# A change to a kernel

A Trainium2 kernel in Tile. Each change is traced through the code before it is run; then its result is given, and at the end why.

## The inputs

The reference program's inputs, by name, type and shape:

~~~text
L0_attn_x: float32 [16, 256, 128]
L0_attn_ln_g: float32 [128]
L0_attn_ln_b: float32 [128]
L0_attn_w_qkv: float32 [1024, 128]
L0_attn_w_out: float32 [128, 512]
L0_ffn_router_w: float32 [128, 8]
L0_ffn_router_b: float32 [8]
L0_ffn_sw1: float32 [128, 256]
L0_ffn_sb1: float32 [256]
L0_ffn_sw2: float32 [256, 128]
L0_ffn_sb2: float32 [128]
L0_ffn_rw1: float32 [8, 128, 256]
L0_ffn_rb1: float32 [8, 256]
L0_ffn_rw2: float32 [8, 256, 128]
L0_ffn_rb2: float32 [8, 128]
L1_attn_ln_w: float32 [128]
L1_attn_ln_b: float32 [128]
L1_attn_uv_w: float32 [640, 128]
L1_attn_uv_b: float32 [640]
L1_attn_gamma: float32 [2, 128]
L1_attn_beta: float32 [2, 128]
L1_attn_w: float32 [127]
L1_attn_o_w: float32 [128, 256]
L1_attn_o_b: float32 [128]
L1_ffn_gate_w: float32 [32, 128]
L1_ffn_gate_bias: float32 [32]
L1_ffn_expert_gate: float32 [32, 64, 128]
L1_ffn_expert_up: float32 [32, 64, 128]
L1_ffn_expert_down: float32 [32, 128, 64]
L1_ffn_shared_gate: float32 [128, 128]
L1_ffn_shared_up: float32 [128, 128]
L1_ffn_shared_down: float32 [128, 128]
~~~

## The kernel

This version passes the check below.

~~~python
import math
from contextlib import ExitStack
import numpy as np
import concourse.bass as bass
import concourse.tile as tile
from concourse import mybir
from concourse.masks import make_identity
from concourse._compat import with_exitstack
F32 = mybir.dt.float32
I32 = mybir.dt.int32
U32 = mybir.dt.uint32
AF = mybir.ActivationFunctionType
ALU = mybir.AluOpType
AX = mybir.AxisListType
PSUM = bass.MemoryType.PSUM
P = 128
B, N, D = 16, 256, 128
T = B * N
G = 512
NG = T // G
NC = G // P
HEADS, DH = 8, 64
E0, H0 = 8, 256
E1, I1 = 32, 64
NGRP = 4
GE = E1 // NGRP
RT = 256
NT0 = 2 * T // RT + E0 - 1
W0 = 2 * H0 + 2
EPS = 1e-5
NEG = -3.4028234663852886e38
TAKEN = -(2.0 ** 127)
ROUTED = 2.5
VEC = {}
for _n, _k in (("ln_g", 1), ("ln_b", 1), ("sb1", 2), ("sb2", 1), ("ln_w1", 1), ("ln_b1", 1),
               ("ub", 2), ("bb", 1), ("bsb", 1), ("g", 2), ("gs", 2), ("be", 2), ("bes", 2), ("ob", 1)):
    VEC[_n] = (sum(k for _, k in VEC.values()), _k)
NVEC = sum(k for _, k in VEC.values())
@with_exitstack
def two_layers(ctx: ExitStack, tc: tile.TileContext, a: dict, out: bass.AP):
    nc = tc.nc
    x_d = a["x"]
    const = ctx.enter_context(tc.tile_pool(name="const", bufs=1))
    keep = ctx.enter_context(tc.tile_pool(name="keep", bufs=NG))
    small = ctx.enter_context(tc.tile_pool(name="small", bufs=4))
    ps = ctx.enter_context(tc.tile_pool(name="ps", bufs=1, space=PSUM))
    rows = ctx.enter_context(tc.tile_pool(name="rows", bufs=2, space=bass.MemoryType.DRAM))
    banks = {"s": 2, "t": 2, "o": 1, "mm": 3}
    turn = [["mm"], 0]
    def bank(tag, name):
        return ps.tile([P, G], F32, tag=tag, name=name, bufs=banks[tag])
    def mm_tile(name):
        tags, n = turn
        turn[1] += 1
        return bank(tags[n % len(tags)], name)
    def acc_tile(name):
        return bank("t", name)
    def load(name, shape, src=None, eng=None, pool=const):
        t = pool.tile(shape, F32, tag=name, name=name)
        (eng or nc.scalar).dma_start(out=t, in_=a[name] if src is None else src)
        return t
    xs = []
    for g in range(NG):
        xg = const.tile([P, NC, D], F32, tag=f"x{g}", name=f"x{g}")
        xs.append(xg)
    x_r = x_d.rearrange("(g c p) d -> g p c d", p=P, c=NC)
    nc.sync.dma_start(out=xs[0], in_=x_r[0])
    vec = load("vec", [P, NVEC])
    first = ExitStack()
    w_a = first.enter_context(tc.tile_pool(name="w_a", bufs=1))
    wv = load("wv", [P, 512], pool=w_a)
    wqk = load("wqk", [P, 512], pool=w_a)
    wqks = load("wqks", [P, 512], pool=w_a)
    cosq = load("cosq", [P, N], pool=w_a, eng=nc.sync)
    sinq = load("sinq", [P, N], pool=w_a, eng=nc.sync)
    cosk = load("cosk", [P, N], pool=w_a, eng=nc.sync)
    sink = load("sink", [P, N], pool=w_a, eng=nc.sync)
    mask = load("mask", [P, 2, N], pool=w_a, eng=nc.sync)
    wo = load("wo", [P, 4, D], pool=w_a)
    rtw = load("rtw", [P, E0])
    rtb = load("rtb", [P, NC, E0], src=a["rtb"].partition_broadcast(P))
    tie0 = load("tie0", [P, E0 * E0], src=a["tie0"].partition_broadcast(P))
    for g in range(1, NG):
        nc.sync.dma_start(out=xs[g], in_=x_r[g])
    upper = load("upper", [P, P])
    steps = load("steps", [P, T // RT], src=a["steps"].partition_broadcast(P))
    tiles = load("tiles", [P, NT0], src=a["tiles"].partition_broadcast(P))
    sw1 = load("sw1", [P, H0])
    sw2 = load("sw2", [P, 2, D])
    rb2 = load("rb2", [E0, D])
    gtw = load("gtw", [P, E1])
    gtb = load("gtb", [P, NC, E1], src=a["gtb"].partition_broadcast(P))
    tieg = load("tieg", [P, NGRP * NGRP], src=a["tieg"].partition_broadcast(P))
    def col(name, i=0):
        at = VEC[name][0] + i
        return vec[:, at : at + 1]
    ident = const.tile([P, P], F32, tag="ident", name="ident")
    make_identity(nc, ident)
    mhalf = const.tile([P, NC], F32, tag="mhalf", name="mhalf")
    nc.gpsimd.memset(mhalf, -0.5)
    ones = const.tile([P, P], F32, tag="ones", name="ones")
    nc.gpsimd.memset(ones, 1.0)
    xn_all = w_a.tile([P, NG * NC, D], F32, tag="xn_all", name="xn_all")
    r2_all = const.tile([P, NG, NC], F32, tag="r2_all", name="r2_all")
    rk_all = const.tile([P, NG * NC, E0], F32, tag="rk_all", name="rk_all")
    pr_all = const.tile([P, NG * NC, E0], F32, tag="pr_all", name="pr_all")
    w0_all = const.tile([P, NG * NC, E0], F32, tag="w0_all", name="w0_all")
    slot_w = const.tile([P, 2, NG * NC], F32, tag="slot_w", name="slot_w")
    slot_at = const.tile([P, 2, NG * NC], U32, tag="slot_at", name="slot_at")
    tile_off = const.tile([P, NT0], I32, tag="tile_off", name="tile_off")
    x_rows = rows.tile([NT0 * RT, D], F32, tag="x_rows", name="x_rows", bufs=1)
    y_rows = rows.tile([NT0 * RT, D], F32, tag="y_rows", name="y_rows", bufs=1)
    def normalise(dst, src, name):
        st = small.tile([P, NC, 6], F32, tag="bst", name=f"bst_{name}")
        mv = small.tile([P, NC, 2], F32, tag="bmv", name=f"bmv_{name}")
        for c in range(NC):
            nc.vector.bn_stats(out=st[:, c, :], in_=src[:, c, :])
        for c in range(NC):
            nc.vector.bn_aggr(out=mv[:, c, :], in_=st[:, c, :])
        ve = small.tile([P, NC], F32, tag="bve", name=f"bve_{name}")
        nc.vector.tensor_scalar(ve, mv[:, :, 1], EPS, None, ALU.add)
        rs = small.tile([P, NC], F32, tag="brs", name=f"brs_{name}")
        nc.gpsimd.tensor_tensor(rs, ve, mhalf, ALU.pow)
        for c in range(NC):
            nc.vector.tensor_scalar(
                dst[:, c, :], src[:, c, :], mv[:, c, 0:1], rs[:, c : c + 1], ALU.subtract, ALU.mult
            )
        return mv[:, :, 1], rs
    def again(r2, var, rs, name):
        ve = small.tile([P, NC], F32, tag="bve2", name=f"bve2_{name}")
        nc.vector.tensor_tensor(ve, rs, rs, ALU.mult)
        nc.vector.tensor_tensor(ve, ve, var, ALU.mult)
        nc.vector.tensor_scalar(ve, ve, EPS, None, ALU.add)
        nc.gpsimd.tensor_tensor(r2, ve, mhalf, ALU.pow)
    def scaled(dst, src, r2):
        for c in range(NC):
            nc.vector.tensor_scalar(dst[:, c, :], src[:, c, :], r2[:, c : c + 1], None, ALU.mult)
    def transposed(src, name):
        t = mm_tile(name)
        for c in range(NC):
            nc.tensor.transpose(t[:, c * P : (c + 1) * P], src[:, c, :], ident)
        return t
    def weights_transposed(w, n, pool, name):
        t = mm_tile(f"{name}_ps")
        for c in range(NC):
            nc.tensor.transpose(t[:n, c * P : (c + 1) * P], w[:, c, :], ident)
        s = pool.tile([n, G], F32, tag=name, name=name)
        nc.vector.tensor_copy(s, t[:n, :])
        return s
    def stored(wT, n, name):
        d = rows.tile([n, G], F32, tag=f"rows{n}", name=f"rows_{name}")
        nc.sync.dma_start(out=d, in_=wT)
        return d
    def before(rank, v, tie, n, name):
        v_o = v.unsqueeze(2).to_broadcast([P, NC, n, n])
        v_i = v.unsqueeze(3).to_broadcast([P, NC, n, n])
        gt = small.tile([P, NC, n, n], F32, tag=f"gt{n}", name=f"gt_{name}", bufs=2)
        eq = small.tile([P, NC, n, n], F32, tag=f"eq{n}", name=f"eq_{name}", bufs=2)
        nc.vector.tensor_tensor(gt, v_o, v_i, ALU.is_gt)
        nc.vector.tensor_tensor(eq, v_o, v_i, ALU.is_equal)
        nc.vector.tensor_tensor(
            eq.rearrange("p c i j -> p c (i j)"),
            eq.rearrange("p c i j -> p c (i j)"),
            tie.unsqueeze(1).to_broadcast([P, NC, n * n]),
            ALU.mult,
        )
        nc.vector.tensor_tensor(gt, gt, eq, ALU.add)
        nc.vector.tensor_reduce(rank, gt, AX.X, ALU.add)
    def route0(g, xnT):
        ps_r = mm_tile(f"rt_{g}")
        ps_r = ps_r[:, : NC * E0].rearrange("p (c e) -> p c e", e=E0)
        for c in range(NC):
            nc.tensor.matmul(ps_r[:, c, :], xnT[:, c * P : (c + 1) * P], rtw, start=True, stop=True)
        yield
        lg = small.tile([P, NC, E0], F32, tag="lg", name=f"lg_{g}")
        nc.vector.tensor_tensor(lg, ps_r, rtb, ALU.add)
        mx = small.tile([P, NC], F32, tag="rmx", name=f"rmx_{g}")
        nc.vector.tensor_reduce(mx, lg, AX.X, ALU.max)
        nc.vector.tensor_tensor(lg, lg, mx.unsqueeze(2).to_broadcast([P, NC, E0]), ALU.subtract)
        pr = pr_all[:, g * NC : (g + 1) * NC, :]
        nc.scalar.activation(pr, lg, AF.Exp)
        yield
        sm = small.tile([P, NC], F32, tag="rsm", name=f"rsm_{g}")
        nc.vector.tensor_reduce(sm, pr, AX.X, ALU.add)
        nc.vector.reciprocal(sm, sm)
        nc.vector.tensor_tensor(pr, pr, sm.unsqueeze(2).to_broadcast([P, NC, E0]), ALU.mult)
        before(rk_all[:, g * NC : (g + 1) * NC, :], pr, tie0, E0, f"r0_{g}")
        yield
    scattered = []
    def places0(wk):
        nch = NG * NC
        fl = lambda t: t.rearrange("p n e -> p (n e)")
        top, sel = (wk.tile([P, nch, E0], F32, tag=f"m{i}", name=f"m{i}", bufs=1) for i in range(2))
        nc.vector.tensor_scalar(fl(sel), fl(rk_all), 2.0, None, ALU.is_lt)
        nc.vector.tensor_scalar(fl(top), fl(rk_all), 0.0, None, ALU.is_equal)
        nc.vector.tensor_tensor(fl(w0_all), fl(sel), fl(pr_all), ALU.mult)
        yield
        acc = sel
        for i in range(5):
            k = 1 << i
            nxt = wk.tile([P, nch, E0], F32, tag=f"cum{i % 2}", name=f"cum{i}", bufs=1)
            nc.vector.tensor_copy(nxt[:, :k, :], acc[:, :k, :])
            nc.vector.tensor_tensor(nxt[:, k:, :], acc[:, k:, :], acc[:, : nch - k, :], ALU.add)
            acc = nxt
            if i == 2:
                yield
        ex = wk.tile([P, nch, E0], F32, tag="ex", name="ex", bufs=1)
        nc.vector.tensor_tensor(ex, acc, sel, ALU.subtract)
        pos_ps = mm_tile("pos_ps")[:, : nch * E0]
        nc.tensor.matmul(pos_ps, upper, fl(sel), start=True, stop=False)
        nc.tensor.matmul(pos_ps, ones, fl(ex), start=False, stop=True)
        cnt = mm_tile("cnt_ps")[:, :E0]
        nc.tensor.matmul(cnt, ones, acc[:, nch - 1, :], start=True, stop=True)
        yield
        ns = T // RT
        full = wk.tile([P, E0, ns], F32, tag="full", name="full", bufs=1)
        nc.vector.tensor_tensor(
            full, cnt.unsqueeze(2).to_broadcast([P, E0, ns]), steps.unsqueeze(1).to_broadcast([P, E0, ns]), ALU.is_gt
        )
        used = wk.tile([P, E0], F32, tag="used", name="used", bufs=1)
        nc.vector.tensor_reduce(used, full, AX.X, ALU.add)
        low = wk.tile([P, E0, E0], F32, tag="low", name="low", bufs=1)
        nc.vector.tensor_tensor(
            low, used.unsqueeze(1).to_broadcast([P, E0, E0]), tie0.rearrange("p (i j) -> p i j", j=E0), ALU.mult
        )
        begin = wk.tile([P, E0], F32, tag="begin", name="begin", bufs=1)
        nc.vector.tensor_reduce(begin, low, AX.X, ALU.add)
        row0 = wk.tile([P, E0], F32, tag="row0", name="row0", bufs=1)
        nc.vector.tensor_scalar(row0, begin, float(RT), None, ALU.mult)
        pos = wk.tile([P, nch, E0], F32, tag="pos", name="pos", bufs=1)
        nc.vector.tensor_tensor(
            pos, pos_ps.rearrange("p (n e) -> p n e", e=E0), row0.unsqueeze(1).to_broadcast([P, nch, E0]), ALU.add
        )
        yield
        nc.vector.tensor_tensor(fl(sel), fl(sel), fl(top), ALU.subtract)
        for s, m in enumerate((top, sel)):
            at = wk.tile([P, nch, E0], F32, tag="at", name=f"at{s}", bufs=1)
            nc.vector.tensor_tensor(at, m, pos, ALU.mult)
            atr = wk.tile([P, nch], F32, tag="atr", name=f"atr{s}", bufs=1)
            nc.vector.tensor_reduce(atr, at, AX.X, ALU.add)
            nc.vector.tensor_copy(slot_at[:, s, :], atr)
        yield
        for s, m in enumerate((top, sel)):
            nc.vector.tensor_tensor(m, m, pr_all, ALU.mult)
            nc.vector.tensor_reduce(slot_w[:, s, :], m, AX.X, ALU.add)
        yield
        le = wk.tile([P, NT0, E0], F32, tag="le", name="le", bufs=1)
        nc.vector.tensor_tensor(
            le, begin.unsqueeze(1).to_broadcast([P, NT0, E0]), tiles.unsqueeze(2).to_broadcast([P, NT0, E0]), ALU.is_le
        )
        ex_t = wk.tile([P, NT0], F32, tag="ex_t", name="ex_t", bufs=1)
        nc.vector.tensor_reduce(ex_t, le, AX.X, ALU.add)
        nc.vector.tensor_scalar(ex_t, ex_t, -1.0, None, ALU.add)
        off = wk.tile([P, NT0], F32, tag="off", name="off", bufs=1)
        nc.vector.tensor_scalar(off, ex_t, float(P), None, ALU.mult)
        nc.vector.tensor_copy(tile_off, off)
        yield
    def scatter0(n):
        for s in range(2):
            ins = nc.gpsimd.indirect_dma_start(
                out=x_rows, out_offset=bass.IndirectOffsetOnAxis(ap=slot_at[:, s, n : n + 1], axis=0),
                in_=xn_all[:, n, :], in_offset=None, bounds_check=NT0 * RT - 1, oob_is_err=True,
            )
            if scattered:
                tc.declare_no_dep(ins.ins, group="places", reason="no two of them write the same row")
            tc.add_to_no_dep_group("places", ins.ins)
            scattered.append(ins)
    yTs, xnTs = [], []
    with first as pa:
        wk = pa.enter_context(tc.tile_pool(name="wkA", bufs=2))
        def routed(g):
            xn = xn_all[:, g * NC : (g + 1) * NC, :]
            again(r2_all[:, g, :], *normalise(xn, xs[g], f"a{g}"), f"b{g}")
            yield
            t = transposed(xn, f"xnT_{g}")
            xnT = keep.tile([P, G], F32, tag="xnT", name=f"xnTs_{g}")
            nc.scalar.copy(xnT, t)
            xnTs.append(xnT)
            yield
            yield from route0(g, xnT)
        xhTs0, vs, oTs, heads = {}, {}, {}, {}
        def prepare(g):
            xh = wk.tile([P, NC, D], F32, tag="xh", name=f"xh_{g}")
            scaled(xh, xn_all[:, g * NC : (g + 1) * NC, :], r2_all[:, g, :])
            yield
            t = transposed(xh, f"xhT_{g}")
            xhT = wk.tile([P, G], F32, tag="xhT", name=f"xhTs_{g}")
            nc.scalar.activation(xhT, t, AF.Identity, bias=col("ln_b"), scale=col("ln_g"))
            xhTs0[g] = xhT
            vs[g] = wk.tile([P, NC, 512], F32, tag="v", name=f"v_{g}")
            yield
        def values(g, c):
            pv = mm_tile(f"pv_{g}_{c}")
            nc.tensor.matmul(pv, xhTs0[g][:, c * P : (c + 1) * P], wv, start=True, stop=True)
            later.append(lambda: nc.scalar.copy(vs[g][:, c, :], pv))
        def over(t):
            return t.unsqueeze(1).to_broadcast([P, 2, N])
        later, turning = [], []
        def rotated(n):
            g, hp = divmod(n, 4)
            h = slice(hp * P, (hp + 1) * P)
            pq = mm_tile(f"pq_{g}_{hp}")
            nc.tensor.matmul(pq, wqk[:, h], xhTs0[g], start=True, stop=True)
            pw = mm_tile(f"pw_{g}_{hp}")
            nc.tensor.matmul(pw, wqks[:, h], xhTs0[g], start=True, stop=True)
            heads[n] = got = []
            def half(what, cs, sn, eng):
                r = wk.tile([P, 2, N], F32, tag=f"rot{what}", name=f"{what}_{g}_{hp}", bufs=3)
                s = wk.tile([P, 2, N], F32, tag="rots", name=f"s{what}_{g}_{hp}", bufs=3)
                nc.vector.tensor_tensor(r, pq.rearrange("p (b n) -> p b n", n=N), over(cs), ALU.mult)
                nc.vector.tensor_tensor(s, pw.rearrange("p (b n) -> p b n", n=N), over(sn), ALU.mult)
                eng.tensor_tensor(r, r, s, ALU.add)
                got.append(r)
            turning.extend((
                lambda: half("q", cosq, sinq, nc.gpsimd), lambda: half("k", cosk, sink, nc.vector)
            ))
        def scores(s):
            q, k = heads[s // 2]
            b = s % 2
            pr = wk.tile([P, 2, 2, N], F32, tag="pr", name=f"p_{s}", bufs=3)
            mx = small.tile([P, 4], F32, tag="amx", name=f"mx_{s}")
            nm = small.tile([P, 4], F32, tag="anm", name=f"nm_{s}")
            sp = [bank("s", f"s_{s}_{h}").rearrange("p (i j) -> p i j", j=N) for h in range(2)]
            for i in range(2):
                for h in range(2):
                    rows = slice(h * DH, (h + 1) * DH)
                    nc.tensor.matmul(
                        sp[h][:, i, :], q[rows, b, i * P : (i + 1) * P], k[rows, b, :], start=True, stop=True
                    )
            for h in range(2):
                for i in range(2):
                    nc.vector.tensor_tensor_reduce(
                        out=pr[:, h, i, :], in0=sp[h][:, i, :], in1=mask[:, i, :], scale=1.0, scalar=NEG,
                        op0=ALU.add, op1=ALU.max, accum_out=mx[:, 2 * h + i : 2 * h + i + 1],
                    )
                nc.vector.tensor_scalar(nm[:, 2 * h : 2 * h + 2], mx[:, 2 * h : 2 * h + 2], -1.0, None, ALU.mult)
            return pr, nm
        def exponentials(s, pr, nm):
            sm = small.tile([P, 4], F32, tag="asm", name=f"sm_{s}")
            for n in range(4):
                row = pr[:, n // 2, n % 2, :]
                nc.scalar.activation(
                    row, row, AF.Exp, bias=nm[:, n : n + 1], scale=1.0, accum_out=sm[:, n : n + 1]
                )
            return sm
        def divided(s, pr, sm):
            nc.vector.reciprocal(sm, sm)
            for n in range(4):
                row = pr[:, n // 2, n % 2, :]
                nc.vector.tensor_scalar(row, row, sm[:, n : n + 1], None, ALU.mult)
        def turned0(s, pr):
            tps = []
            for h in range(2):
                tp = bank("t", f"t_{s}_{h}")
                for j in range(2):
                    for i in range(2):
                        at = j * N + i * P
                        nc.tensor.transpose(tp[:, at : at + P], pr[:, h, i, j * P : (j + 1) * P], ident)
                tps.append(tp)
            return tps
        def evicted(s, tps):
            pT = wk.tile([P, 2, 2, N], F32, tag="pT", name=f"pT_{s}")
            for h in range(2):
                nc.scalar.copy(pT[:, h].rearrange("p j i -> p (j i)"), tps[h])
            return pT
        def attended(s, pT):
            g, (hp, b) = s // 8, divmod(s % 8, 2)
            if s % 8 == 0:
                oTs[g] = wk.tile([P, 4, G], F32, tag="oT", name=f"oT_{g}")
            op = bank("o", f"o_{s}")[:, :N]
            for j in range(2):
                for h in range(2):
                    nc.tensor.matmul(
                        op[h * DH : (h + 1) * DH, :],
                        vs[g][:, 2 * b + j, (2 * hp + h) * DH : (2 * hp + h + 1) * DH],
                        pT[:, h, j, :], start=(j == 0), stop=(j == 1),
                    )
            nc.scalar.copy(oTs[g][:, hp, b * N : (b + 1) * N], op)
        def project(g):
            oT = oTs.pop(g)
            yp = mm_tile(f"y0_{g}")
            for hp in range(4):
                nc.tensor.matmul(yp, wo[:, hp, :], oT[:, hp, :], start=(hp == 0), stop=(hp == 3))
            yT = keep.tile([P, G], F32, tag="yT", name=f"yT_{g}")
            nc.scalar.activation(yT, yp, AF.Identity, bias=col("sb2"))
            yTs.append(yT)
        NS = NG * 8
        sc, pTs, sms = {}, {}, {}
        order = mybir.EngineType
        with tc.manual_schedule(engines={order.PE, order.DVE, order.Activation, order.Pool}):
            routing = {g: routed(g) for g in range(NG)}
            preparing = {g: prepare(g) for g in range(NG)}
            def step(gens, g, n=1):
                if 0 <= g < NG:
                    for _ in range(n):
                        next(gens[g], None)
            step(routing, 0)
            step(preparing, 0, 2)
            rotated(0)
            for f in turning:
                f()
            turning.clear()
            step(routing, 0, 2)
            step(routing, 1)
            step(preparing, 1)
            for c in range(NC):
                values(0, c)
            for f in later:
                f()
            later.clear()
            step(routing, 0, 2)
            step(routing, 1)
            rotated(1)
            for s in range(-2, NS + 1):
                g, r = divmod(s, 8)
                if 0 <= s < NS:
                    tps = turned0(s, sc.pop(s)[0])
                if 0 <= s + 1 < NS:
                    sms[s + 1] = exponentials(s + 1, *sc[s + 1])
                if 0 <= s < NS:
                    pTs[s] = evicted(s, tps)
                for f in later:
                    f()
                later.clear()
                for f in turning:
                    f()
                turning.clear()
                if s < 0:
                    step(routing, 1, 2)
                else:
                    if s % 4 == 0:
                        step(routing, s // 4 + 1)
                    step(routing, s // 4 + 2)
                if s == 24:
                    placing = places0(wk)
                if 24 <= s < 31:
                    next(placing)
                if r == 0:
                    step(preparing, g + 1)
                if s >= 0 and r == 6:
                    step(preparing, g + 2)
                if 0 <= s + 1 < NS:
                    divided(s + 1, sc[s + 1][0], sms.pop(s + 1))
                if s + 2 < NS:
                    sc[s + 2] = scores(s + 2)
                if s >= 1:
                    attended(s - 1, pTs.pop(s - 1))
                if s % 2 and 2 <= (s + 5) // 2 < NS // 2:
                    rotated((s + 5) // 2)
                if s < 0:
                    continue
                if r == 2 and g:
                    project(g - 1)
                if r in (4, 6) and g + 1 < NG:
                    values(g + 1, r - 4)
                    values(g + 1, r - 3)
                if s == 10:
                    zero = w_a.tile([P, 2 * D], F32, tag="zero", name="zero")
                    nc.gpsimd.memset(zero, 0.0)
                    x_r0 = x_rows.rearrange("(t p c) d -> p t (c d)", p=P, c=2)
                    nc.sync.dma_start(out=x_r0, in_=zero.unsqueeze(1).to_broadcast([P, NT0, 2 * D]))
                if 30 <= s < 62:
                    scatter0(s - 30)
            project(NG - 1)
    turn[0] = ["mm", "s", "mm", "o", "mm", "s"]
    late = ctx.enter_context(tc.tile_pool(name="late", bufs=1))
    spread = ctx.enter_context(tc.tile_pool(name="spread", bufs=4))
    uvu = load("uvu", [P, 256], pool=late, eng=nc.sync)
    uvv = load("uvv", [P, 256], pool=late, eng=nc.sync)
    uvb = load("uvb", [P, P], pool=late, eng=nc.sync)
    uvs = load("uvs", [P, P], pool=late, eng=nc.sync)
    vb = load("vb", [P, 256], src=a["vb"].partition_broadcast(P), pool=late, eng=nc.sync)
    cosr = load("cosr", [P, N], pool=late, eng=nc.sync)
    sinr = load("sinr", [P, N], pool=late, eng=nc.sync)
    biasT = load("biasT", [P, 2, N], pool=late, eng=nc.sync)
    ow = load("ow", [P, 2, D], pool=late, eng=nc.sync)
    sg = load("sg", [P, P], pool=late, eng=nc.sync)
    su = load("su", [P, P], pool=late, eng=nc.sync)
    sd = load("sd", [P, D], pool=late, eng=nc.sync)
    with ExitStack() as pb:
        wk = pb.enter_context(tc.tile_pool(name="wkB", bufs=2))
        def shared0(g):
            wT = weights_transposed(w0_all[:, g * NC : (g + 1) * NC], E0, wk, "wT0")
            yp = acc_tile(f"y1_{g}")
            nc.tensor.matmul(yp, rb2, wT, start=True, stop=False)
            for c in range(2):
                hp = mm_tile(f"hs_{g}_{c}")
                nc.tensor.matmul(hp, sw1[:, c * P : (c + 1) * P], xnTs[g], start=True, stop=True)
                h = wk.tile([P, G], F32, tag="hs", name=f"hss_{g}_{c}", bufs=4)
                nc.scalar.activation(h, hp, AF.Gelu, bias=col("sb1", c))
                nc.tensor.matmul(yp, sw2[:, c, :], h, start=False, stop=(c == 1))
            nc.vector.tensor_tensor(yTs[g], yTs[g], yp, ALU.add)
        xr = x_rows.rearrange("(t c p) d -> t p c d", p=P, c=2)
        yr = y_rows.rearrange("(t c p) d -> t p c d", p=P, c=2)
        offs = {}
        def fetched(t):
            if t % 8 == 0:
                n = min(8, NT0 - t)
                got = nc.values_load_multi_w_load_instructions(
                    tile_off[0:1, t : t + n], engines=[mybir.EngineType.SP], min_val=0, max_val=(E0 - 1) * P,
                    skip_runtime_bounds_check_because="a count of comparisons, from 0 to 7, times 128",
                )[1]
                for i in range(n):
                    offs[t + i] = got[i]
            we = wk.tile([P, W0], F32, tag="we", name=f"we_{t}", bufs=6)
            nc.sync.dma_start(out=we, in_=a["ex0"][bass.ds(offs[t], P), :])
            xt = wk.tile([P, 2, D], F32, tag="xt", name=f"xt_{t}", bufs=6)
            ins = nc.sync.dma_start(out=xt, in_=xr[t])
            for sc in scattered:
                tc.add_manual_dep(
                    ins.ins, sc.ins.name, mybir.DependencyInfo(mybir.DependencyClass.Sync, mybir.DependencyReason.DATA),
                    reason="rows from all tokens",
                )
            return we, xt
        def turned(t, we, xt):
            tp = mm_tile(f"xtT_{t}")[:, :RT]
            for c in range(2):
                nc.tensor.transpose(tp[:, c * P : (c + 1) * P], xt[:, c, :], ident)
            xT = wk.tile([P, RT], F32, tag="xT", name=f"xT_{t}", bufs=4)
            nc.vector.tensor_copy(xT, tp)
            return we, xT
        def hidden(t, we, xT):
            hp = mm_tile(f"h0_{t}").rearrange("p (c t) -> p c t", t=RT)
            h = wk.tile([P, 2, RT], F32, tag="h", name=f"h0s_{t}", bufs=4)
            for c in range(2):
                nc.tensor.matmul(hp[:, c, :], we[:, c * P : (c + 1) * P], xT, start=True, stop=True)
            for c in range(2):
                at = 2 * H0 + c
                nc.scalar.activation(h[:, c, :], hp[:, c, :], AF.Gelu, bias=we[:, at : at + 1])
            return we, h
        def down(t, we, h):
            yp = mm_tile(f"yr_{t}")[:, : 2 * D].rearrange("p (c d) -> p c d", d=D)
            for ch in range(2):
                for c in range(2):
                    nc.tensor.matmul(
                        yp[:, ch, :], h[:, c, ch * P : (ch + 1) * P], we[:, H0 + c * D : H0 + (c + 1) * D],
                        start=(c == 0), stop=(c == 1),
                    )
            y = wk.tile([P, 2, D], F32, tag="yt", name=f"yt_{t}", bufs=4)
            nc.vector.tensor_copy(y, yp)
            nc.sync.dma_start(out=yr[t], in_=y)
        shared0(0)
        stage = [fetched, turned, hidden, down]
        at = [0, 4, 5, 6]
        state = {}
        for t in range(NT0 + at[-1]):
            for f, d in zip(stage, at):
                i = t - d
                if 0 <= i < NT0:
                    state[i] = f(i, *state.get(i, ()))
        for g in range(1, NG):
            shared0(g)
        eg = load("eg", [P, E1 // 2, P], pool=late, eng=nc.sync)
        eu = load("eu", [P, E1 // 2, P], pool=late, eng=nc.sync)
        ed = load("ed", [P, E1 // 2, D], pool=late, eng=nc.sync)
    with ExitStack() as pc:
        wk = pc.enter_context(tc.tile_pool(name="wkC", bufs=2))
        xn1Ts, xhTs, scs = {}, {}, {}
        def finish0(g):
            yg = wk.tile([P, NC * 2, D], F32, tag="yg", name=f"yg_{g}", bufs=1)
            for c in range(NC):
                for s in range(2):
                    nc.gpsimd.indirect_dma_start(
                        out=yg[:, 2 * c + s, :], out_offset=None, in_=y_rows,
                        in_offset=bass.IndirectOffsetOnAxis(
                            ap=slot_at[:, s, g * NC + c : g * NC + c + 1], axis=0
                        ),
                        bounds_check=NT0 * RT - 1, oob_is_err=True,
                    )
            yield
            t = transposed(yTs[g].rearrange("p (c t) -> p c t", t=P), f"yt_{g}")
            nc.vector.tensor_tensor(xs[g], xs[g], t.rearrange("p (c d) -> p c d", d=D), ALU.add)
            for c in range(NC):
                for s in range(2):
                    nc.vector.scalar_tensor_tensor(
                        xs[g][:, c, :], yg[:, 2 * c + s, :], slot_w[:, s, g * NC + c : g * NC + c + 1],
                        xs[g][:, c, :], ALU.mult, ALU.add,
                    )
            yield
            xn = wk.tile([P, NC, D], F32, tag="xn", name=f"xn1_{g}")
            r2 = small.tile([P, NC], F32, tag="brs2", name=f"brs2_{g}")
            again(r2, *normalise(xn, xs[g], f"c{g}"), f"d{g}")
            nc.gpsimd.tensor_tensor(xs[g], xs[g], xn, ALU.add)
            t = transposed(xn, f"xn1T_{g}")
            xnT = wk.tile([P, G], F32, tag="xn1T", name=f"xn1Ts_{g}")
            nc.scalar.copy(xnT, t)
            xn1Ts[g] = xnT
            yield
            xh = wk.tile([P, NC, D], F32, tag="xh", name=f"xh1_{g}")
            scaled(xh, xn, r2)
            t = transposed(xh, f"xh1T_{g}")
            xhT = wk.tile([P, G], F32, tag="xh1T", name=f"xh1Ts_{g}")
            nc.scalar.activation(xhT, t, AF.Identity, bias=col("ln_b1"), scale=col("ln_w1"))
            xhTs[g] = xhT
            yield
            gl = mm_tile(f"gl_{g}")
            for c in range(NC):
                nc.tensor.matmul(
                    gl[:, c * E1 : (c + 1) * E1], xnT[:, c * P : (c + 1) * P], gtw, start=True, stop=True
                )
            sc = wk.tile([P, NC, E1], F32, tag="sc", name=f"sc_{g}")
            nc.scalar.activation(sc.rearrange("p c e -> p (c e)"), gl[:, : NC * E1], AF.Sigmoid)
            scs[g] = sc
            yield
        def route1(g):
            sc = scs[g]
            ch = small.tile([P, NC, E1], F32, tag="ch", name=f"ch_{g}")
            nc.vector.tensor_tensor(ch, sc, gtb, ALU.add)
            t8 = small.tile([P, NC * NGRP, 8], F32, tag="t8", name=f"t8_{g}")
            chg = ch.rearrange("p c (q e) -> p (c q) e", e=GE)
            for n in range(NC * NGRP):
                nc.vector.max(out=t8[:, n, :], in_=chg[:, n, :])
            gs = small.tile([P, NC, NGRP], F32, tag="gsum", name=f"gs_{g}")
            nc.vector.tensor_tensor(gs.rearrange("p c q -> p (c q)"), t8[:, :, 0], t8[:, :, 1], ALU.add)
            rk = small.tile([P, NC, NGRP], F32, tag="grk", name=f"grk_{g}")
            before(rk, gs, tieg, NGRP, f"r1_{g}")
            nc.vector.tensor_scalar(rk, rk, 2.0, None, ALU.is_lt)
            nc.vector.tensor_tensor(
                chg, chg, rk.rearrange("p c q -> p (c q)").unsqueeze(2).to_broadcast([P, NC * NGRP, GE]), ALU.mult
            )
            nc.vector.tensor_scalar(ch, ch, 0.0, None, ALU.add)
            m8 = small.tile([P, NC, 8], F32, tag="m8", name=f"m8_{g}")
            rp = small.tile([P, NC, E1], F32, tag="rp", name=f"rp_{g}")
            for c in range(NC):
                nc.vector.max(out=m8[:, c, :], in_=ch[:, c, :])
            for c in range(NC):
                nc.vector.match_replace(
                    out=rp[:, c, :], in_to_replace=m8[:, c, :], in_values=ch[:, c, :], imm_value=TAKEN
                )
            w = small.tile([P, NC, E1], F32, tag="w1", name=f"w1_{g}")
            nc.vector.scalar_tensor_tensor(w, rp, TAKEN, sc, ALU.is_equal, ALU.mult)
            sm = small.tile([P, NC], F32, tag="wsm", name=f"wsm_{g}")
            nc.vector.tensor_reduce(sm, w, AX.X, ALU.add)
            nc.vector.tensor_scalar(sm, sm, 1e-20, None, ALU.add)
            nc.vector.reciprocal(sm, sm)
            nc.vector.tensor_tensor(w, w, sm.unsqueeze(2).to_broadcast([P, NC, E1]), ALU.mult)
            nc.vector.tensor_scalar(w, w, ROUTED, None, ALU.mult)
            d = stored(weights_transposed(w, E1, wk, "wT1"), E1, f"r1_{g}")
            got = []
            pairs = d.rearrange("(n two) t -> two n t", two=2)
            for q in range(E1 // 4):
                bc = spread.tile([P, 2, G], F32, tag="bc", name=f"bc1_{g}_{q}")
                for h in range(2):
                    nc.sync.dma_start(
                        out=bc[h * I1 : (h + 1) * I1],
                        in_=pairs[h, 2 * q : 2 * q + 2, :].partition_broadcast(I1),
                    )
                got.append(bc)
            return got
        def gau(g, zp):
            xhT = xhTs[g]
            u = wk.tile([P, 2, G], F32, tag="u", name=f"u_{g}", bufs=1)
            base = []
            for what, w, b in (("b", uvb, col("bb")), ("s", uvs, col("bsb"))):
                pb_ = mm_tile(f"pb{what}_{g}")
                nc.tensor.matmul(pb_, w, xhT, start=True, stop=True)
                t = wk.tile([P, G], F32, tag=f"base{what}", name=f"base{what}_{g}", bufs=1)
                nc.scalar.activation(t, pb_, AF.Silu, bias=b)
                base.append(t)
            v = wk.tile([P, NC, 256], F32, tag="v1", name=f"v1_{g}")
            for c2 in range(NC // 2):
                pv = mm_tile(f"pv1_{g}_{c2}").rearrange("p (c e) -> p c e", e=256)
                for c in range(2):
                    at = (2 * c2 + c) * P
                    nc.tensor.matmul(pv[:, c, :], xhT[:, at : at + P], uvv, start=True, stop=True)
                vv = v[:, 2 * c2 : 2 * c2 + 2, :]
                nc.vector.tensor_tensor(vv, pv, vb.unsqueeze(1).to_broadcast([P, 2, 256]), ALU.add)
                nc.scalar.activation(vv, vv, AF.Silu)
            for e in range(2):
                pu = mm_tile(f"pu_{g}_{e}")
                nc.tensor.matmul(pu, uvu[:, e * P : (e + 1) * P], xhT, start=True, stop=True)
                nc.scalar.activation(u[:, e, :], pu, AF.Silu, bias=col("ub", e))
            qk = []
            for n in range(2):
                r = wk.tile([P, 2, N], F32, tag=f"r1{n}", name=f"r1{n}_{g}")
                s = wk.tile([P, 2, N], F32, tag="r1s", name=f"r1s{n}_{g}")
                rf, sf = (t.rearrange("p b n -> p (b n)") for t in (r, s))
                nc.vector.tensor_scalar(rf, base[0], col("g", n), col("be", n), ALU.mult, ALU.add)
                nc.vector.tensor_scalar(sf, base[1], col("gs", n), col("bes", n), ALU.mult, ALU.add)
                nc.vector.tensor_tensor(r, r, cosr.unsqueeze(1).to_broadcast([P, 2, N]), ALU.mult)
                nc.gpsimd.tensor_tensor(s, s, sinr.unsqueeze(1).to_broadcast([P, 2, N]), ALU.mult)
                nc.gpsimd.tensor_tensor(r, r, s, ALU.add)
                qk.append(r)
            q, k = qk
            gated = wk.tile([P, 2, G], F32, tag="gated", name=f"gated_{g}")
            yield
            kerns = []
            for b in range(2):
                sp = mm_tile(f"s1_{g}_{b}")
                for j in range(2):
                    nc.tensor.matmul(
                        sp[:, j * N : (j + 1) * N], k[:, b, j * P : (j + 1) * P], q[:, b, :], start=True, stop=True
                    )
                kn = wk.tile([P, 2, N], F32, tag="kn", name=f"kn_{g}_{b}")
                kf = kn.rearrange("p j i -> p (j i)")
                nc.vector.scalar_tensor_tensor(
                    kf, sp, 1.0 / math.sqrt(128.0), biasT.rearrange("p j i -> p (j i)"), ALU.mult, ALU.add
                )
                nc.vector.scalar_tensor_tensor(kf, kf, 0.0, kf, ALU.max, ALU.mult)
                kerns.append(kn)
            yield
            for b in range(2):
                op = mm_tile(f"o1_{g}_{b}").rearrange("p (e i) -> p e i", i=N)
                for e in range(2):
                    for j in range(2):
                        nc.tensor.matmul(
                            op[:, e, :], v[:, 2 * b + j, e * P : (e + 1) * P], kerns[b][:, j, :],
                            start=(j == 0), stop=(j == 1),
                        )
                at = slice(b * N, (b + 1) * N)
                nc.vector.tensor_tensor(gated[:, :, at], op, u[:, :, at], ALU.mult)
            yield
            for e in range(2):
                nc.tensor.matmul(zp, ow[:, e, :], gated[:, e, :], start=False, stop=False)
            yield
        def finish1(g, zp):
            z = wk.tile([P, G], F32, tag="z", name=f"z_{g}", bufs=1)
            nc.scalar.activation(z, zp, AF.Identity, bias=col("ob"))
            t = transposed(z.rearrange("p (c t) -> p c t", t=P), f"zt_{g}")
            o = wk.tile([P, NC, D], F32, tag="o", name=f"out_{g}")
            nc.vector.tensor_tensor(o, xs[g], t.rearrange("p (c d) -> p c d", d=D), ALU.add)
            nc.sync.dma_start(out=out.rearrange("(g c p) d -> g p c d", p=P, c=NC)[g], in_=o)
        last = None
        for _ in finish0(0):
            pass
        wT = None
        for g in range(NG):
            xnT = xn1Ts[g]
            zp = acc_tile(f"z_{g}")
            queue = []
            attention = gau(g, zp)
            if g == 0:
                wT = route1(0)
                next(attention)
                next(attention)
            wT_next = None
            coming = finish0(g + 1) if g + 1 < NG else None
            for n in range(-1, E1 // 2):
                wg, wu, wd = (sg, su, sd) if n < 0 else (eg[:, n, :], eu[:, n, :], ed[:, n, :])
                gp = mm_tile(f"g1_{g}_{n}")
                nc.tensor.matmul(gp, wg, xnT, start=True, stop=True)
                up = mm_tile(f"u1_{g}_{n}")
                nc.tensor.matmul(up, wu, xnT, start=True, stop=True)
                h = wk.tile([P, G], F32, tag="h1", name=f"h1_{g}_{n}", bufs=4)
                nc.scalar.activation(h, gp, AF.Silu)
                nc.vector.tensor_tensor(h, h, up, ALU.mult)
                if n >= 0:
                    nc.vector.tensor_tensor(h, h, wT[n // 2][:, n % 2, :], ALU.mult)
                queue.append((wd, h))
                if len(queue) > 2:
                    w, r = queue.pop(0)
                    nc.tensor.matmul(zp, w, r, start=(n == 1), stop=False)
                if n == 0 and last is not None:
                    finish1(*last)
                if n in (2, 5, 8, 11) and not (g == 0 and n < 8):
                    next(attention)
                if n in (-1, 3, 4, 6, 7) and coming is not None:
                    next(coming)
                if n == 9 and g + 1 < NG:
                    wT_next = route1(g + 1)
            for w, r in queue:
                nc.tensor.matmul(zp, w, r, start=False, stop=(r is queue[-1][1]))
            wT = wT_next
            last = (g, zp)
        finish1(*last)
def _tables():
    f = np.float32
    c = {}
    inv = (f(1.0) / (10000.0 ** (np.arange(0, DH, 2) / DH)).astype(f)).astype(f)
    t = np.arange(3 * P, dtype=f)
    ang = (t[:, None] * inv[None, :]).astype(f).astype(np.float64)
    sbase = (np.arange(0, DH, 2) + 0.4 * DH) / (1.4 * DH)
    scale = sbase[None, :] ** ((t[:, None] - 192.0) / 64.0)
    def rows(m):
        return np.ascontiguousarray(np.tile(m.T, (4, 1)).astype(f))
    sign = np.repeat([-1.0, 1.0, -1.0, 1.0], 32)[:, None].astype(f)
    q, k = slice(P, 3 * P), slice(0, 2 * P)
    c["cosq"] = rows(np.cos(ang[q]) * scale[q] * DH ** -0.5)
    c["sinq"] = rows(np.sin(ang[q]) * scale[q] * DH ** -0.5) * sign
    c["cosk"] = rows(np.cos(ang[k]) / scale[k])
    c["sink"] = rows(np.sin(ang[k]) / scale[k]) * sign
    i, j = np.arange(N)[:, None], np.arange(N)[None, :]
    m = np.where(np.abs(i - j) > P, f(NEG), f(0)).astype(f)
    c["mask"] = m.reshape(2, P, N).transpose(1, 0, 2)
    inv = (10000.0 ** (np.arange(64) / 64)).astype(f)
    ang = (np.arange(N, dtype=f)[:, None] * inv[None, :]).astype(f).astype(np.float64)
    c["cosr"] = np.tile(np.cos(ang).T, (2, 1)).astype(f)
    c["sinr"] = np.concatenate([-np.sin(ang).T, np.sin(ang).T]).astype(f)
    c["upper"] = np.triu(np.ones((P, P), f), 1)
    c["steps"], c["tiles"] = np.arange(T // RT, dtype=f) * RT, np.arange(NT0, dtype=f)
    for name, n in (("tie0", E0), ("tieg", NGRP)):
        c[name] = np.tril(np.ones((n, n), f), -1).reshape(-1)
    return {n: np.ascontiguousarray(v, dtype=f) for n, v in c.items()}
def _laid_out(v):
    d = {}
    d["x"] = v["L0_attn_x"].reshape(T, D)
    qk, vv = v["L0_attn_w_qkv"][:512], v["L0_attn_w_qkv"][512:]
    d["wqk"] = qk.T
    d["wqks"] = qk.reshape(HEADS, 2, 32, D)[:, ::-1].reshape(512, D).T
    d["wv"] = vv.T
    d["wo"] = v["L0_attn_w_out"].T.reshape(4, P, D).transpose(1, 0, 2)
    d["rtw"] = v["L0_ffn_router_w"]
    d["rtb"] = np.tile(v["L0_ffn_router_b"], (NC, 1))
    d["sw1"] = v["L0_ffn_sw1"]
    d["sw2"] = v["L0_ffn_sw2"].reshape(2, P, D).transpose(1, 0, 2)
    d["ex0"] = np.concatenate([
        v["L0_ffn_rw1"], v["L0_ffn_rw2"].reshape(E0, 2, P, D).transpose(0, 2, 1, 3).reshape(E0, P, H0),
        v["L0_ffn_rb1"].reshape(E0, 2, P).transpose(0, 2, 1)], axis=2).reshape(E0 * P, W0)
    d["rb2"] = v["L0_ffn_rb2"]
    uw, ub = v["L1_attn_uv_w"], v["L1_attn_uv_b"]
    def swap(m):
        return np.concatenate([m[64:], m[:64]])
    d["uvu"], d["uvv"] = uw[:256].T, uw[256:512].T
    d["uvb"], d["uvs"] = uw[512:].T, swap(uw[512:]).T
    d["vb"] = ub[256:512]
    w = v["L1_attn_w"]
    diagonals = np.concatenate([np.repeat(w[:1], 65), w, w, np.repeat(w[126:], 192)])
    toeplitz = np.lib.stride_tricks.sliding_window_view(diagonals[::-1], N)[::-1]
    d["biasT"] = toeplitz.reshape(2, P, N).transpose(1, 0, 2)
    d["ow"] = v["L1_attn_o_w"].T.reshape(2, P, D).transpose(1, 0, 2)
    d["gtw"] = v["L1_ffn_gate_w"].T
    d["gtb"] = np.tile(v["L1_ffn_gate_bias"], (NC, 1))
    for n, src in (("eg", "expert_gate"), ("eu", "expert_up")):
        d[n] = v["L1_ffn_" + src].reshape(E1 // 2, P, D).transpose(2, 0, 1)
    d["ed"] = v["L1_ffn_expert_down"].reshape(E1 // 2, 2, D, I1).transpose(1, 3, 0, 2).reshape(P, E1 // 2, D)
    d["sg"], d["su"] = v["L1_ffn_shared_gate"].T, v["L1_ffn_shared_up"].T
    d["sd"] = v["L1_ffn_shared_down"].T
    ga, be = v["L1_attn_gamma"], v["L1_attn_beta"]
    cols = {
        "ln_g": v["L0_attn_ln_g"], "ln_b": v["L0_attn_ln_b"], "sb1": v["L0_ffn_sb1"].reshape(2, P),
        "sb2": v["L0_ffn_sb2"], "ln_w1": v["L1_attn_ln_w"],
        "ln_b1": v["L1_attn_ln_b"], "ub": ub[:256].reshape(2, P), "bb": ub[512:], "bsb": swap(ub[512:]),
        "g": ga, "gs": np.stack([swap(r) for r in ga]), "be": be, "bes": np.stack([swap(r) for r in be]),
        "ob": v["L1_attn_o_b"],
    }
    d["vec"] = np.concatenate([cols[n].reshape(-1, P) for n in VEC]).T
    return {n: np.ascontiguousarray(m) for n, m in d.items()}
def kernel(**inputs):
    import concourse.bacc as _bacc
    from concourse.bass_utils import run_bass_kernel_spmd as _run
    arrays = {**_laid_out({n: np.asarray(m) for n, m in inputs.items()}), **_tables()}
    nc = _bacc.Bacc("TRN2", target_bir_lowering=False, num_devices=1)
    given, args = {}, {}
    for name, m in arrays.items():
        given[f"in_{name}_dram"] = m
        args[name] = nc.dram_tensor(f"in_{name}_dram", m.shape, mybir.dt.from_np(m.dtype), kind="ExternalInput").ap()
    got = nc.dram_tensor("out_0_dram", (T, D), F32, kind="ExternalOutput").ap()
    with tile.TileContext(nc) as tc:
        two_layers(tc, args, got)
    r = _run(nc, [given], core_ids=[0])
    return r.results[0]["out_0_dram"].reshape(B, N, D)
~~~

## The check

Each version is built for the chip and then run in the instruction-level simulator with its race detector on. The run must end, and the outputs must be finite and agree with the reference within bounds. A version can fail by a data race, a semaphore race, a deadlock, NaN or inf, wrong values, a read of memory that it has not written, or a refusal by the build. The simulator fills memory that was never written with NaN and refuses most reads of bytes that still belong to an earlier tile. Tile gives a tile its slot at its first write; tiles of one tag take their slots in the order in which the code first writes them, while other ready work may be reordered; a deadlock over slots is found when the kernel is built.

## Change 1, to the kernel above

~~~diff
--- before.py
+++ after.py
@@ -317,7 +317,7 @@
         def scores(s):
             q, k = heads[s // 2]
             b = s % 2
-            pr = wk.tile([P, 2, 2, N], F32, tag="pr", name=f"p_{s}", bufs=3)
+            pr = wk.tile([P, 2, 2, N], F32, tag="pr", name=f"p_{s}", bufs=4)
             mx = small.tile([P, 4], F32, tag="amx", name=f"mx_{s}")
             nm = small.tile([P, 4], F32, tag="anm", name=f"nm_{s}")
             sp = [bank("s", f"s_{s}_{h}").rearrange("p (i j) -> p i j", j=N) for h in range(2)]
@@ -411,38 +411,37 @@
             step(routing, 0, 2)
             step(routing, 1)
             rotated(1)
-            for s in range(-2, NS + 1):
+            pieces = [(routing, g) for g in range(2, NG) for _ in range(6)]
+            for s in range(-3, NS + 1):
                 g, r = divmod(s, 8)
                 if 0 <= s < NS:
                     tps = turned0(s, sc.pop(s)[0])
-                if 0 <= s + 1 < NS:
-                    sms[s + 1] = exponentials(s + 1, *sc[s + 1])
+                if 0 <= s + 2 < NS:
+                    sms[s + 2] = exponentials(s + 2, *sc[s + 2])
                 if 0 <= s < NS:
                     pTs[s] = evicted(s, tps)
                 for f in later:
                     f()
                 later.clear()
+                if 0 <= s + 1 < NS:
+                    divided(s + 1, sc[s + 1][0], sms.pop(s + 1))
+                if s + 3 < NS:
+                    sc[s + 3] = scores(s + 3)
                 for f in turning:
                     f()
                 turning.clear()
                 if s < 0:
                     step(routing, 1, 2)
-                else:
-                    if s % 4 == 0:
-                        step(routing, s // 4 + 1)
-                    step(routing, s // 4 + 2)
-                if s == 24:
-                    placing = places0(wk)
-                if 24 <= s < 31:
-                    next(placing)
+                elif s < len(pieces):
+                    step(*pieces[s])
                 if r == 0:
                     step(preparing, g + 1)
                 if s >= 0 and r == 6:
                     step(preparing, g + 2)
-                if 0 <= s + 1 < NS:
-                    divided(s + 1, sc[s + 1][0], sms.pop(s + 1))
-                if s + 2 < NS:
-                    sc[s + 2] = scores(s + 2)
+                if s == 38:
+                    placing = places0(wk)
+                if 38 <= s < 45:
+                    next(placing)
                 if s >= 1:
                     attended(s - 1, pTs.pop(s - 1))
                 if s % 2 and 2 <= (s + 5) // 2 < NS // 2:
@@ -459,8 +458,9 @@
                     nc.gpsimd.memset(zero, 0.0)
                     x_r0 = x_rows.rearrange("(t p c) d -> p t (c d)", p=P, c=2)
                     nc.sync.dma_start(out=x_r0, in_=zero.unsqueeze(1).to_broadcast([P, NT0, 2 * D]))
-                if 30 <= s < 62:
-                    scatter0(s - 30)
+                if 44 <= s < 62:
+                    for n in range((s - 44) * 16 // 9, (s - 43) * 16 // 9):
+                        scatter0(n)
             project(NG - 1)
     turn[0] = ["mm", "s", "mm", "o", "mm", "s"]
     late = ctx.enter_context(tc.tile_pool(name="late", bufs=1))
@@ -539,7 +539,8 @@
             y = wk.tile([P, 2, D], F32, tag="yt", name=f"yt_{t}", bufs=4)
             nc.vector.tensor_copy(y, yp)
             nc.sync.dma_start(out=yr[t], in_=y)
-        shared0(0)
+        for g in range(NG):
+            shared0(g)
         stage = [fetched, turned, hidden, down]
         at = [0, 4, 5, 6]
         state = {}
@@ -548,8 +549,6 @@
                 i = t - d
                 if 0 <= i < NT0:
                     state[i] = f(i, *state.get(i, ()))
-        for g in range(1, NG):
-            shared0(g)
         eg = load("eg", [P, E1 // 2, P], pool=late, eng=nc.sync)
         eu = load("eu", [P, E1 // 2, P], pool=late, eng=nc.sync)
         ed = load("ed", [P, E1 // 2, D], pool=late, eng=nc.sync)
~~~

### Trace

1. The hunks, in order.
 - `scores`: tag `pr` goes from 3 to 4 buffers, each `2*2*256*4` = 4096 bytes per partition.
 - Main loop: starts at -3. `exponentials` moves to s+2 and `scores` to s+3. `divided` stays at s+1, but it and `scores` now come before `turning`.
 - Routing: one piece per iteration from the list `pieces`.
 - `places0`: moves to s = 38..44.
 - Scatter: s = 44..61, with a computed range of n.
 - Phase B: all `shared0(g)` run before the expert pipeline. This touches tags `wT0`, `hs`, the PSUM tags, and `yTs`.

2. Space for the fourth `pr` slot. Bytes per partition while `wkA` is open:
 - `const`: eight `x` of 2048 = 16384, the rest about 9440, giving 25824.
 - `keep`: 16 × 2048 = 32768.
 - `small`: about 16640.
 - `w_a`: 31744 (including `xn_all` 16384 and `zero` 1024).
 - `wkA`: xh 4096, xhT 4096, v 16384, three rot tags 18432, pr 16384, pT 8192, oT 16384, tiles of `places0` about 9728; 93696.
 - The sum is 200672. The Trainium skill's SBUF page gives about 208 KiB usable (212992), so some 12 KiB remain. The `late` pool opens only after `with first as pa` closes.

3. Pipeline start. At s=-3 only `scores(0)` runs, on `heads[0]`, whose halves were run before the loop. At s=-2: `exponentials(0)`, `scores(1)`. At s=-1: `exponentials(1)`, `divided(0)` with `sms.pop(0)`, `scores(2)`. At s=0: `turned0(0)`, `exponentials(2)`, `divided(1)`, `scores(3)`. Each dictionary entry exists when read: `sc[s + 2]` was set one iteration before, and `sc[s + 1]` is popped only at the next trip.

4. Pipeline end. At s=60, `scores(63)`; s=61, `exponentials(63)`; s=62, `divided(63)`; s=63, `turned0(63)`; s=64, `attended(63)`. All 64 are covered.

5. Does `scores`, now ahead of `turning`, unpack an empty list from `q, k = heads[s // 2]`? `rotated(n)` runs at odd s = 2n-5, its halves at 2n-4, and `scores(2n)` is called at iteration 2n-3. For n=2: rotated at -1, halves at 0, `scores(4)` at 1. For n=1: rotated before the loop, halves at -3, `scores(2)` at -1. For n=31: 57, 58, 59. The halves always precede by one trip.

6. Slots of `pr`. `scores(s+3)` takes the slot of `pr[s-1]`, whose last reader is `turned0(s-1)`, one trip earlier. The live tiles are s, s+1, s+2, s+3: exactly four. The small tags have 4 buffers: `nm` for s+3 is written after `exponentials(s-1)` has long been issued; `sm` lives for two tiles. The `rot` tags: n replaces n-3, last read by `scores(2n-5)` at 2n-8, before the write at 2n-4.

7. Cycles over the fixed engine orders. PE `turned0(s)` needs `divided(s)` from trip s-1 and the `t` banks from `evicted(s-1)`. ACT `exponentials(s+2)` needs the reduces of trip s-1. DVE `divided(s+1)` needs ACT's work of trip s-1. PE `scores(s+3)` needs the two `s` banks, freed by the reduces of trip s-1. Every edge points backwards in code order.

8. Can the three `mm` banks block PE before a reader that itself waits on PE? The deferred readers are `rotated` (two tiles, odd s), `values` (two, r = 4 or 6), and `ps_r` of `route0`, held to the next piece. The worst case is ps_r + 2 = 3. On the next trip `later` and `turning` empty the two before any new `mm` tile, since turned0, scores and attended use t, s and o. The next routing piece then reads `ps_r`. `project` at r=2 takes one tile and reads it at once. At s=40, `prepare(6)` uses one tile and frees it through ACT; then `pos_ps` and `cnt` stay until s=41, where they are read ahead of `rotated`. PE is never waiting on something behind itself.

9. Routing completeness. `routed` has 2 + 3 yields, so five calls do all its work and the sixth ends it. Routing 0 gets 1+2+2 before the loop. Routing 1 gets 2 there and 2 in each of -3, -2, -1. `pieces` holds 6×6 = 36 entries for g=2..7, trips 0..35; g=7 finishes its ranks at s=34. `prepare(g)` starts at 6+8(g-2), and `xn` and `r2_all` for g arrive at 6(g-2): 0 against 6 for g=2, 30 against 46 for g=7. `xnTs` is appended in order of g.

10. `places0` reads all of `rk_all` and `pr_all` from s=38, after s=34. Its yields: selection, i==2, counts, pos, slot_at, slot_w, tile_off = 7, and 38..44 makes seven `next` calls. No `StopIteration`. `slot_at` is written at s=42.

11. Scatter range: s=44 gives range(0,1), s=45 range(1,3), s=52 range(14,16), s=61 range(30,32). All n from 0 to 31 occur once. The zero fill at s=10 writes `x_rows` and is not in group "places", so its order with each scatter remains tracked. `fetched` adds a Sync dependency on every entry of `scattered`. The SWDGE rings see up to four scatters per trip, rather than two; their completion waits on no compute engine. The scatters within the group write distinct rows.

12. Other reuse in phase A: `xhT[g]` at 8(g-1) replaces g-2, last used by `rotated` at 8g-15. `v[g]` is first written at 8g-3, after `attended(8g-9)` at 8g-8. `pT[s]` replaces s-2, read at s-1.

13. Phase B. Each `shared0(g)` needs `w0_all`, `xnTs[g]` and `yTs[g]`; all exist after `project(NG - 1)`. `yp` takes a `t` bank and is read by the add that ends the call; two slots cycle. `hs` (4) and `wT0` (2) are released inside each call. Moving seven calls shifts which of mm, s, o the expert tiles get, yet each `mm_tile` in `turned`, `hidden` and `down` is read in the function that writes it. The total count of `turn` is unchanged, so phase C sees the same tags as before.

14. Accumulation: each `yp` group has a bank of its own, and `start=True` on the `rb2` matmul opens it. Per the Trainium skill's PSUM page, a first matmul clears bits over its bank × the quadrants it writes; no other group shares that bank.

15. Weighing. No fault was found. The riskiest new access is the write of `pr[s+3]` into the fourth slot while s, s+1 and s+2 are live; `tps = turned0(s, sc.pop(s)[0])` of the earlier trip closes it. Next is `scores` before `turning`, closed by the trip count in step 5. The forecast is that the version passes, with a small remainder for scheduling details not printed.

Verdict before the run: it passes the check (chance of passing: 90 in 100).

### Result

The version passed the check. It also gave the right result on a Trainium2 chip.

## Why change 1 passed

A near version deadlocked:

~~~text
DeadlockException: Deadlock detected!
Tile pv_5_3_2864 (needed by I-2865, InstMatmult from kernel.py::294) is waiting for a slot of tag 'mm' of pool 'ps' (bufs=3); all of that tag's slots are held by cnt_ps_2854, pos_ps_2851, pv_5_2_2862.
If the tiles on a line above must be live at the same time, raise bufs= for their tag or give some of them another tag.
  line 847, in kernel: with tile.TileContext(nc) as tc:
~~~

From that version to this one:

~~~diff
--- before.py
+++ after.py
@@ -439,7 +439,7 @@
                 if s >= 0 and r == 6:
                     step(preparing, g + 2)
-                if s == len(pieces):
+                if s == 38:
                     placing = places0(wk)
-                if len(pieces) <= s < len(pieces) + 7:
+                if 38 <= s < 45:
                     next(placing)
                 if s >= 1:
@@ -459,6 +459,6 @@
                     x_r0 = x_rows.rearrange("(t p c) d -> p t (c d)", p=P, c=2)
                     nc.sync.dma_start(out=x_r0, in_=zero.unsqueeze(1).to_broadcast([P, NT0, 2 * D]))
-                if 43 <= s < 63:
-                    for n in range((s - 43) * 8 // 5, (s - 42) * 8 // 5):
+                if 44 <= s < 62:
+                    for n in range((s - 44) * 16 // 9, (s - 43) * 16 // 9):
                         scatter0(n)
             project(NG - 1)
~~~

The riskiest place is the third `next(placing)`. It allocates `pos_ps` and `cnt_ps`, two of the three `mm` slots, and yields; both are read only at the fourth call, one trip later.

The near version has `if s == len(pieces):`, so it starts at s = 36 and the third call falls at s = 38. There r = 6 and g = 4, so `values(g + 1, r - 4)` and `values(g + 1, r - 3)` allocate `pv_5_2` and `pv_5_3` in the same trip. The copy of `pv_5_2` sits in `later` until the next trip, and the reads of the other two belong to the fourth `next(placing)` of that trip. PE stops at `pv_5_3`. On trip 39 ACT must first run `evicted(39)`, and DVE the reduces of `scores(42)`; both need PE work that stands behind `pv_5_3`, so no reader is reached. The message names exactly these holders: `cnt_ps_2854`, `pos_ps_2851`, `pv_5_2_2862`.

With `if s == 38:` the third call is at s = 40. r = 0 calls no `values`, and `rotated` runs only at odd s. `prepare(6)` takes its tile before `placing`, and ACT empties it at once. At s = 41, `next(placing)` reads both tiles before `rotated(23)` asks for two.

The rule comes from the message (bufs=3, all slots held) and from the code's order under `tc.manual_schedule`.

The trace in hindsight. Step 8 decided it: at s = 40, `pos_ps` and `cnt` are held alone and are read at s = 41 ahead of `rotated`. That is the hazard on which the near version deadlocked.

Step 5 is false in "always precede by one trip": for n = 1 the halves run at -3 and `scores(2)` at -1, two trips; the halves of n = 0 run before the loop. The conclusion stands.

Step 8 is false in "The worst case is ps_r + 2 = 3": before the loop, `rt_0` and the four tiles of `values(0, c)` are all written ahead of their reads in the code. That is harmless, because ACT can copy `pv_0_0` without any later PE work and so frees a slot.

Step 6 holds for `rotq` and `rotk` only: `rots` is written twice for each n, and each tile is read by the add in the same half.

Step 15 ranked the fourth `pr` slot as the riskiest access, while the near version's message names `mm`. The result settles the remainder it left for scheduling, for this build only.

To carry over. When a generator that holds PSUM tiles across a yield is moved to other trips of a manually ordered loop, count, for the trip of that yield, every other tile of the same tag whose reader is also deferred behind work that needs PE, against bufs.
